# A change to a kernel

A Trainium2 kernel in raw Bass. Each change is traced through the code before it is run; then its result is given, and at the end why.

## The inputs

From the reference program:

~~~python
kernel_name = 'mk_cond_seq_d2_seqx_r4_04f29e'
~~~

The reference program's inputs, by name, type and shape:

~~~text
x: float32 [8, 512, 256]
itok_B_0_7: int32 [8]
itok_B_34_63: int32 [8]
fside_Bx16xSxS_0: float32 [8, 16, 512, 512]
mask_Bx1xSxS_bk0: bool [8, 1, 512, 512]
L0_cond_Wi: float32 [8, 256, 1024]
L0_cond_bi: float32 [8, 1024]
L0_cond_Wo: float32 [8, 1024, 256]
L0_cond_bo: float32 [8, 256]
L0_cond_gamma: float32 [8, 256]
L0_cond_beta: float32 [8, 256]
L1_cond_W_ada: float32 [256, 512]
L1_cond_b_ada: float32 [512]
L1_cond_Wq: float32 [256, 256]
L1_cond_bq: float32 [256]
L1_cond_Wk: float32 [256, 256]
L1_cond_bk: float32 [256]
L1_cond_Wv: float32 [256, 256]
L1_cond_bv: float32 [256]
L1_cond_Wo: float32 [256, 256]
L1_cond_bo: float32 [256]
L1_cond_W1: float32 [256, 1024]
L1_cond_b1: float32 [1024]
L1_cond_W2: float32 [1024, 256]
L1_cond_b2: float32 [256]
L1_cond_g2: float32 [256]
L1_cond_beta2: float32 [256]
~~~

## The kernel

This version passes the check below. Parts that the changes do not touch are left out, as marked.

~~~python
from contextlib import ExitStack
import concourse.bass as bass
from concourse import mybir
F32 = mybir.dt.float32
F32R = mybir.dt.float32r
BF16 = mybir.dt.bfloat16
I32 = mybir.dt.int32
U8 = mybir.dt.uint8
ALU = mybir.AluOpType
ACT = mybir.ActivationFunctionType
AX = mybir.AxisListType
B, S, D, I, H, HD = 8, 512, 256, 1024, 16, 16
NT = S // 128
NK = D // 128
NM = I // 128
VW = HD + 1
# ... lines 17 to 28 stand in the diff
MIX = [0, 1, 1, 1, 1, 1, 2, 2, 1, 1, 1, 1, 1, 1, 0]
SIDE_A, SIDE_C = (1, 3), (1, 2, 3)
PI = 3.1415925
class Port:
    def __init__(self, e):
        self.e, self.passed = e, {}
    def wait_ge(self, sem, n):
        if n > self.passed.get(sem.name, 0):
            self.e.wait_ge(sem, n)
            self.passed[sem.name] = n
# ... lines 39 to 42 left out
def bc(a, n):
    return a.unsqueeze(1).broadcast_to([128, n, D])
def advance(steps, n):
    for _ in range(n):
        if next(steps, "end") == "end":
            return
# ... lines 49 to 59 stand in the diff
def evacs(n):
    full, rest = divmod(max(n + 1 - ALONE, 0), 5)
    a = min(n + 1, ALONE) + full * len(ON_ACT) + sum(i < rest for i in ON_ACT)
    return a, n + 1 - a
def on_pool(u):
    return u >= BY_PE and u % 4 != 3
def masks(u, half):
    return 2 * sum(on_pool(i) for i in range(u)) + half + 1
def program(nc, x, x_t, itok, tstep, bias, mask, Wi, bi, Wo0, bo0, gam, bet, Wada, bada, Wq, bq, Wk, bk, Wv, bv,
            Wo, bo, W1, b1, W2, b2, g2, be2, ident, freqs, out):
    with ExitStack() as ctx:
        def sem(name):
            return ctx.enter_context(nc.semaphore(name))
        def dram(name, shape, dt):
            return nc.dram_tensor(name, shape, dt, kind="Internal").ap()
        def sbuf(stack, name, shape, dt=F32):
            return stack.enter_context(nc.sbuf_tensor(f"t_{name}", shape, dt))
        def psum(stack, name, shape):
            return stack.enter_context(nc.psum_tensor(name, shape, F32))
        sc_qk = dram("sc_qk", [B, 2, 128, 3, NK, S], F32)
        sc_v = dram("sc_v", [B, 128, NT, H * VW], F32)
# ... lines 81 to 83 left out
        d_id, d_it, d_c, d_w, d_xt, d_wi, d_wo, d_v, d_ss, d_ssb = (sem(f"d_{n}") for n in ("id", "it", "c", "w", "xt", "wi", "wo", "v", "ss", "ssb"))
        d_wi0 = [sem(f"d_wi0{i}") for i in range(4)]
        d_x, d_s, d_bi, d_p, d_x2 = ([sem(f"d_{n}{i}") for i in range(2)] for n in ("x", "s", "bi", "p", "x2"))
        d_b = [sem(f"d_b{i}") for i in range(NB)]
        d_q, d_m, d_vb, d_o = ([sem(f"d_{n}{i}") for i in range(2)] for n in ("q", "m", "vb", "o"))
        d_cw, d_rb = sem("d_cw"), sem("d_rb")
        d_l, d_r, d_out = ([sem(f"d_{n}{i}") for i in range(2)] for n in ("l", "r", "out"))
        p_hid, p_down, p_x2T, p_q, p_v, p_emb = (sem(f"p_{n}") for n in ("hid", "down", "x2T", "q", "v", "emb"))
        a_gelu, a_hTh, a_xTh, a_wih, a_woh, a_x2Th, a_qh, a_wsm, a_sin = (
            sem(f"a_{n}") for n in ("gelu", "hTh", "xTh", "wih", "woh", "x2Th", "qh", "wsm", "sin"))
# ... lines 94 to 100 stand in the diff
        g_M, g_dn, g_n, g_cw = (sem(f"g_{n}") for n in ("M", "dn", "n", "cw"))
        p_cT, p_prj, p_lT, p_up, p_dn = (sem(f"p_{n}") for n in ("cT", "prj", "lT", "up", "dn"))
        a_cTh, a_lTh, a_gel2, a_fTh = (sem(f"a_{n}") for n in ("cTh", "lTh", "gel2", "fTh"))
        v_cTl, v_lTl, v_x3, v_hl, v_fTl, v_os = (sem(f"v_{n}") for n in ("cTl", "lTl", "x3", "hl", "fTl", "os"))
        g_xbo, g_x3b = sem("g_xbo"), sem("g_x3b")
        base = ctx.enter_context(ExitStack())
        idf = sbuf(base, "idf", [128, 128])
        idb = sbuf(base, "idb", [128, 128], BF16)
        half = sbuf(base, "half", [128, NT])
        na, nr = ([sbuf(base, f"{n}{i}", [128, NT]) for i in range(2)] for n in ("na", "nr"))
        with ExitStack() as st:
            psH = [psum(st, f"psH{i}", [128, 512]) for i in range(NH)]
            psO = psum(st, "psO", [128, NT, D])
            psQ = [psum(st, f"psQ{i}", [128, 512]) for i in range(2)]
            wi_f, wo_f = sbuf(st, "wi_f", [128, NK, I]), sbuf(st, "wo_f", [128, NM, D])
            wi_s = [sbuf(st, f"wi{n}", [128, NK, I], F32R) for n in "hl"]
            xt = sbuf(st, "xt", [128, NK, S])
            xT = [sbuf(st, f"xT{n}", [128, NK, S], F32R) for n in "hl"]
            wo_s = [sbuf(st, f"wo{n}", [128, NM, D], F32R) for n in "hl"]
            hT = [sbuf(st, f"hT{n}", [128, NM, S], F32R) for n in "hl"]
# ... lines 121 to 125 left out
            bis = [sbuf(st, f"bi{i}", [128, NM]) for i in range(2)]
            ob = [sbuf(st, f"ob{i}", [128, 3, D]) for i in range(2)]
            xb = [sbuf(st, f"xb{i}", [128, NT, D]) for i in range(2)]
            r1, y1 = sbuf(st, "r1", [128, NT, D]), sbuf(st, "y1", [128, NT, D])
            x2T = [sbuf(st, f"x2T{n}", [128, NK, S], F32R) for n in "hl"]
# ... lines 131 to 136 left out
            v17 = sbuf(st, "v17", [128, NT, H, VW])
            parts = [sbuf(st, f"parts{i}", [128, 2, NK, S]) for i in range(2)]
            wstage = {"q": y1, "k": r1, "v": xb[1]}
            wad, bad, emo = parts[0][:, 0, :, :], parts[1][0:B, 0, 0, :], parts[1][0:B, 0, 1, :]
        with ExitStack() as st:
# ... lines 142 to 159 stand in the diff
            cr = sbuf(st, "cr", [128, NT, H, VW])
            den = cr[:, :, :, HD]
            cx = sbuf(st, "cx", [128, NT, D])
            ws = {"o": (Wo, NK, D), "1": (W1, NK, I), "2": (W2, NM, D)}
            wl = {n: [sbuf(st, f"cw{n}{p}", [128, k, w], F32R) for p in "hl"] for n, (_, k, w) in ws.items()}
            rb, b1c = sbuf(st, "rb", [128, 4, D]), sbuf(st, "b1c", [128, NM])
            wf = sbuf(st, "wf", [128, 512])
        with ExitStack() as st:
            psX2 = psum(st, "psX2", [128, NK, 512])
            psA2 = psum(st, "psA2", [128, NT, D])
            psH2 = [psum(st, f"psH2{i}", [128, 512]) for i in range(2)]
            psO2 = psum(st, "psO2", [128, NT, D])
            ccs, cxs = [sbuf(st, "cin1", [128, NT, D])], [sbuf(st, "rin1", [128, NT, D])]
            cT = [sbuf(st, f"cT{n}", [128, NK, S], F32R) for n in "hl"]
            lT = [sbuf(st, f"lT{n}", [128, NK, S], F32R) for n in "hl"]
            chf = [sbuf(st, f"chf{i}", [128, S]) for i in range(3)]
            fT = [sbuf(st, "chTh", [128, NM, S], F32R)]
            x3 = [sbuf(st, f"x3{i}", [128, NT, D]) for i in range(2)]
# ... lines 178 to 184 stand in the diff
            hl = [sbuf(st, f"hl{i}", [128, NT, D]) for i in range(2)]
            os_.append(sbuf(st, "os1", [128, NT, D]))
        def qk_bank(b, n, mt):
            return psH[mt] if n and b < B - 2 else psQ[mt]
        w_chunks, load_w_at, split_w_at, at = {}, {}, {}, 100
# ... lines 190 to 194 left out
        def sync_program(e):
            P = Port(e)
            def load(signal, dst, src):
                e.dma_start(dst, src).then_inc(signal, 16)
            load(d_id, idf[:, :], ident)
            load(d_it, itk[:, :], itok.rearrange("(a b) -> a b", a=1))
            load(d_xt, xt[:, :, :], kpn(x_t[0]))
            load(d_c, tsb[:, :], tstep.rearrange("(a b) -> a b", a=1).broadcast_to([128, B]))
# ... lines 203 to 209 left out
            def load_small(b):
                for n, a in enumerate((bo0, gam, bet)):
                    load(d_s[b % 2], ob[b % 2][:, n, :], a[ix(b), :].broadcast_to([128, D]))
            def load_x(b):
                load(d_x[b % 2], xs[b % 2][:, :, :], rows(x[b]))
            for i in range(4):
                sl = slice(i * I // 4, (i + 1) * I // 4)
# ... lines 217 to 223 left out
            load(d_w, bad, bada.rearrange("(a n) -> a n", a=1).broadcast_to([B, 2 * D]))
            load(d_w, bqk[:, 0, :], bq)
            load(d_w, bqk[:, 1, :], bk)
            load(d_w, bvb[:, :], bv.rearrange("(a n) -> a n", a=1).broadcast_to([128, D]))
# ... lines 228 to 235 left out
            def next_xt(b):
                if b < B:
                    if b == 1:
                        P.wait_ge(v_xT0, 1)
                    P.wait_ge(g_xTl, b - 1)
                    load(d_xt, xt[:, :, :], kpn(x_t[b]))
            def next_wi(b):
                if b < B:
                    P.wait_ge(v_wi0, 2)
                    P.wait_ge(g_wil, b + 1)
                    load(d_wi, wi_f[:, :, :], Wi[ix(b), :, :].rearrange("e (k p) i -> p (e k) i", p=128))
            def next_wo(b):
                if b < B:
                    P.wait_ge(v_wo0, 2)
                    P.wait_ge(g_wol, b + 1)
                    load(d_wo, wo_f[:, :, :], Wo0[ix(b), :, :].rearrange("e (m p) n -> p (e m) n", p=128))
            def next_x(b):
                if b < B:
                    P.wait_ge(g_xb, b - 1)
# ... lines 255 to 259 left out
            def next_small(b):
                if b < B:
                    P.wait_ge(v_y1, b - 1)
                    P.wait_ge(g_xb, b - 1)
                    load_small(b)
            def store_part(b, n, a):
                P.wait_ge(v_ql, 4 * b + 2 * n + 2)
                dst = sc_qk[b, n].rearrange("p i k s -> p i (k s)")
                src = parts[n][:, :, :, :].rearrange("p c k s -> p c (k s)")
                if n == 0 and a == 0:
                    load(d_p[n], dst[:, 0:2, :], src[:, 0:1, :].broadcast_to([128, 2, NK * S]))
                elif n == 0:
                    load(d_p[n], dst[:, 2:3, :], src[:, 1:2, :])
                elif a == 0:
                    load(d_p[n], dst[:, 0:2, :], src[:, 0:2, :])
                else:
                    load(d_p[n], dst[:, 2:3, :], src[:, 0:1, :])
# ... lines 277 to 292 left out
            next_wi(2)
            P.wait_ge(v_emo, 1)
            load(d_ss, sc_ss[:, :], emo)
            P.wait_ge(d_ss, 16)
            load(d_ssb, ss[:, :, :], sc_ss.unsqueeze(0).broadcast_to([128, B, 2 * D]))
# ... lines 298 to 314 stand in the diff
            def load_v(b):
                P.wait_ge(d_v, 16 * (b + 1))
                P.wait_ge(p_pv, 4 * (b - 1))
                load(d_vb[b % 2], vs[b % 2][:, :, :, :].rearrange("p t h v -> p t (h v)"), sc_v[b])
            def first_attention_loads():
                P.wait_ge(g_wil, B + 1)
                load_bias(0)
                P.wait_ge(g_wol, B + 1)
                load_bias(1)
# ... lines 324 to 329 stand in the diff
                next_x(i + 2)
                next_bi(i + 2)
                next_small(i + 1)
                next_xt(i + 2)
                next_wi(i + 2)
# ... lines 335 to 341 left out
            def first_stage_over():
                P.wait_ge(v_v, 4 * B)
                P.wait_ge(v_ql, 4 * B)
                P.wait_ge(v_x2Tl, NK * B)
            def attention_loads(n):
                nonlocal nextb
                while nextb < min(UNITS, n // NT + NB) and n >= 4 * (nextb - NB) + 3 + LAG + 1:
# ... lines 349 to 352 left out
                if n == 88:
                    first_stage_over()
# ... lines 355 to 363 left out
                    if wd > 512:
                        load(d_cw, wf[:, :], kpn(a)[:, c * 512 // wd, c * 512 % wd:c * 512 % wd + 512])
                    else:
                        load(d_cw, wf[:, :].rearrange("p (k n) -> p k n", n=wd), kpn(a)[:, c * 512 // wd:(c + 1) * 512 // wd, :])
                if n == 90:
# ... lines 369 to 378 stand in the diff
                    load_v(n // 64 + 1)
                if n == N - 7:
                    P.wait_ge(p_T, N - 12)
                    load_ctx(0)
                    load_x2(0)
                m = n - LAG - CLAG - 2 - 3 * PSTEP - SLAG
                if 0 <= m < N and m % 64 == 63:
# ... lines 386 to 393 left out
            P.wait_ge(p_down, NT * B)
            for u in range(2, NB):
                load_bias(u)
            nextb, at = NB, 0
# ... lines 398 to 414 left out
            while at <= N + LAG - 1:
                attention_loads(at)
                at += 1
            P.wait_ge(p_T, N)
            load_ctx(1)
            load_x2(1)
            while at < N + 40:
# ... lines 422 to 438 left out
            for i in range(2):
                hs = slice(2 * i, 2 * i + 2)
                P.wait_ge(v_os, B + i)
                load(d_out[(B - 1) % 2], rows(out[B - 1])[:, hs, :], os_[(B - 1) % 2][:, hs, :])
            P.wait_ge(d_out[0], 16 * B // 2)
            P.wait_ge(d_out[1], 16 * (B // 2 + 1))
        def tensor_program(e):
            P = Port(e)
            def mm3(dst, pairs, signal, each=()):
                last = 3 * len(pairs) - 1
                for i, (lh, rh) in enumerate(pairs):
                    for w in each[i:i + 1]:
                        P.wait_ge(*w)
                    for j, (a, c) in enumerate(((0, 0), (0, 1), (1, 0))):
                        n = 3 * i + j
                        ins = e.matmul(dst, lh[a], rh[c], start=n == 0, stop=n == last)
                ins.then_inc(signal, 1)
            def hidden(b, m):
                ms = slice(m * 128, (m + 1) * 128)
                if b == 0:
                    P.wait_ge(v_wi0, m // 4 + 1)
                    P.wait_ge(g_wil, m // 4 + (m // 2) % 2)
                    P.wait_ge(v_xT0, 1)
                else:
                    P.wait_ge(g_wil, b + 2)
                    P.wait_ge(g_xTl, b)
# ... lines 465 to 467 left out
                mm3(psH[m % NH][:, :], [([w[:, kk, ms] for w in wi_s], [z[:, kk, :] for z in xT]) for kk in range(NK)], p_hid)
            def down(b, t):
                ts = slice(t * 128, (t + 1) * 128)
                if b == 0:
                    P.wait_ge(v_wo0, 2)
                    P.wait_ge(g_wol, 2)
                else:
                    P.wait_ge(g_wol, b + 2)
                P.wait_ge(v_r1, b)
                mm3(psO[:, t, :], [([z[:, m, ts] for z in hT], [w[:, m, :] for w in wo_s]) for m in range(NM)], p_down,
                    each=[(v_hTl, 8 * b + m + 1) for m in range(NM)])
            def turn_x2(b):
# ... lines 480 to 482 left out
                for kk in range(NK):
                    P.wait_ge(v_v, 4 * b - 2 + 2 * kk)
                    for t in range(NT):
                        ins = e.transpose(psQ[kk][:, t * 128:(t + 1) * 128], x2[b % 2][:, t, kk * 128:(kk + 1) * 128], idf[:, :])
                    ins.then_inc(p_x2T, 1)
            def qkv(b):
                for n, w in enumerate("qk"):
                    for mt in range(NK):
                        ms = slice(mt * 128, (mt + 1) * 128)
# ... lines 492 to 497 left out
                        mm3(qk_bank(b, n, mt)[:, :], [([u[:, kk, ms] for u in wsm[w]], [z[:, kk, :] for z in x2T]) for kk in range(NK)], p_q)
                        yield
                for half in range(2):
                    for t in (2 * half, 2 * half + 1):
                        ts = slice(t * 128, (t + 1) * 128)
                        P.wait_ge(v_wsm, 3)
                        P.wait_ge(v_ql, 4 * b + half + 1 + (0 if b < B - 2 else NK))
                        mm3(psQ[half][:, (t % 2) * D:(t % 2 + 1) * D],
                            [([z[:, kk, ts] for z in x2T], [u[:, kk, :] for u in wsm["v"]]) for kk in range(NK)], p_v)
                    yield
            def embedding():
                P.wait_ge(v_exr, 1)
                P.wait_ge(d_w, 128)
                for c in range(2):
                    ins = e.matmul(psQ[0][0:B, :], em[:, 6, c * B:(c + 1) * B], wad[:, c, :], start=c == 0, stop=c == 1)
                ins.then_inc(p_emb, 1)
            def first_stage():
                for i in range(B):
                    for m in range(NM):
# ... lines 517 to 525 left out
            def first_stage_end():
                for _ in qkv(B - 2):
                    yield
                yield
                turn_x2(B - 1)
                yield
                for _ in qkv(B - 1):
# ... lines 533 to 562 stand in the diff
                a, v = evacs(16 * gi + 15)
                P.wait_ge(a_ev, a)
                P.wait_ge(v_ev, v)
                P.wait_ge(d_vb[b % 2], 16 * (b // 2 + 1))
                P.wait_ge(v_C, gi)
                P.wait_ge(v_vz, 1)
                for g in range(4):
                    u = 4 * gi + g
                    ins = e.matmul(psV[32 * g:32 * g + VW, :], vs[b % 2][:, kk, u % H, :], pt[u % NP][:, kk, :], start=kk == 0, stop=kk == NT - 1)
                if kk == NT - 1:
                    ins.then_inc(p_pv, 1)
            def turn_c_out(gi):
                P.wait_ge(a_cv, gi + 1)
                for t in range(NT):
# ... lines 577 to 593 stand in the diff
                        context(m // 16, kk)
                m = n - LAG - CLAG - 2 - 3 * PSTEP
                if 0 <= m < N and m % 16 == 15:
                    turn_c_out(m // 16)
            def turn(src, signal):
                for kk in range(NK):
                    for t in range(NT):
                        ins = e.transpose(psX2[:, kk, t * 128:(t + 1) * 128], src[:, t, kk * 128:(kk + 1) * 128], idf[:, :])
                ins.then_inc(signal, 1)
# ... lines 603 to 612 left out
            def project(b, t):
                ts = slice(t * 128, (t + 1) * 128)
# ... lines 615 to 617 left out
                mm3(psA2[:, t, :], [([z[:, kk, ts] for z in (lT if b == 1 else cT)], [u[:, kk, :] for u in wl["o"]]) for kk in range(NK)], p_prj)
            def up(b, m):
                ms = slice(m * 128, (m + 1) * 128)
# ... lines 621 to 623 left out
                mm3(psH2[m % 2][:, :], [([w[:, kk, ms] for w in wl["1"]], [z[:, kk, :] for z in lT]) for kk in range(NK)], p_up)
            def down2(b, t):
                ts = slice(t * 128, (t + 1) * 128)
                P.wait_ge(g_cw, 9)
                P.wait_ge(v_os, b)
                mm3(psO2[:, t, :], [([z[:, m, ts] for z in fT], [w[:, m, :] for w in wl["2"]]) for m in range(NM)], p_dn,
                    each=[(v_fTl, 8 * b + m + 1) for m in range(NM)])
# ... lines 631 to 643 left out
            while at <= N + LAG - 1:
                attention(at)
                at += 1
            P.wait_ge(v_max, N)
            turn_c(0)
            while at <= N + LAG + CLAG + 3 * PSTEP - 1:
                attention(at)
                at += 1
            P.wait_ge(a_ev, evacs(N - 1)[0])
            P.wait_ge(v_ev, evacs(N - 1)[1])
# ... lines 654 to 656 left out
            while at < N + 40:
# ... lines 658 to 663 left out
            for b in range(B):
                for m in range(NM):
# ... lines 666 to 676 left out
        def scalar_program(e):
            P = Port(e)
            def copy(dst, src, signal):
                e.activation(dst, src, ACT.Copy).then_inc(signal, 1)
            def split_xt(b):
                P.wait_ge(d_xt, 16 * (b + 1))
                P.wait_ge(p_hid, 8 * b)
                for h in range(1):
                    copy(xT[0][:, :, :], xt[:, :, :], a_xTh)
            def split_wi(b):
                if b == 0:
                    for i in range(4):
                        sl = slice(i * I // 4, (i + 1) * I // 4)
                        P.wait_ge(d_wi0[i], 16)
                        copy(wi_s[0][:, :, sl], wi_f[:, :, sl], a_wih)
                else:
                    P.wait_ge(d_wi, 16 * b)
                    P.wait_ge(p_hid, 8 * b)
                    copy(wi_s[0][:, :, :], wi_f[:, :, :], a_wih)
            def split_wo0():
                P.wait_ge(d_wo, 16)
                for i in range(4):
                    sl = slice(i * D // 4, (i + 1) * D // 4)
                    copy(wo_s[0][:, :, sl], wo_f[:, :, sl], a_woh)
# ... lines 701 to 704 left out
            def hidden(b, m):
                f = psH[m % NH]
                k = 8 * b + m
                P.wait_ge(p_hid, k + 1)
                P.wait_ge(d_bi[b % 2], 16 * (b // 2 + 1))
                e.activation(f[:, :], f[:, :], ACT.Gelu, bias=bis[b % 2][:, m:m + 1]).then_inc(a_gelu, 1)
                P.wait_ge(a_gelu, k + 1)
                P.wait_ge(p_down, NT * b)
                copy(hT[0][:, m, :], f[:, :], a_hTh)
            def turn_x2(b):
                for kk in range(NK):
                    P.wait_ge(p_x2T, NK * b + kk + 1)
                    P.wait_ge(p_v, 4 * b)
                    copy(x2T[0][:, kk, :], psQ[kk][:, :], a_x2Th)
            def qkv(b):
                for n in range(2):
                    for mt in range(NK):
# ... lines 722 to 725 left out
                        e.activation(parts[n][:, 0, mt, :].bitcast(F32R), qk_bank(b, n, mt)[:, :], ACT.Identity, bias=bqk[:, n, mt:mt + 1]).then_inc(a_qh, 1)
                        yield
                for half in range(2):
# ... lines 729 to 737 left out
            def first_stage():
                split_xt(0)
                split_wi(0)
                for i in range(B):
                    for m in range(NM):
# ... lines 743 to 756 left out
            def first_stage_end():
                for _ in qkv(B - 2):
                    yield
                yield
                turn_x2(B - 1)
                yield
                for _ in qkv(B - 1):
# ... lines 764 to 781 stand in the diff
                copy(cv[:, :], psV[:, :], a_cv)
            def read_mask(b, t):
                P.wait_ge(d_m[b % 2], 16 * (b // 2 + 1))
                if b > 1:
                    P.wait_ge(p_sc, 64 * (b - 1))
                    P.wait_ge(g_M, masks(16 * (b - 1) - 2, 1))
                e.activation(mb[b % 2][:, t, :], mk[:, t, :], ACT.Copy, scale=NEG).then_inc(a_mb, 1)
            def split_w(w, c):
                cs = slice(c * 512, (c + 1) * 512)
                P.wait_ge(d_cw, 16 * (w_chunks[w] + c + 1))
                copy(wl[w][0].rearrange("p k n -> p (k n)")[:, cs], wf[:, :], a_cw)
            def attention(n):
                if n in split_w_at:
                    split_w(*split_w_at[n])
                if n < N and n // 64 + 1 < B and n % 4 == 1 and 33 <= n % 64 < 49:
                    read_mask(n // 64 + 1, n % 64 // 4 - 8)
                if 0 <= n - LAG < N and evac_on_act(n - LAG):
                    evac(n - LAG)
                if 0 <= n - XLAG < N:
                    exps(n - XLAG)
                m = n - LAG - CLAG - PSTEP * (NT - 1)
                if 0 <= m < N and m % 16 == 15:
                    context_out(m // 16)
            def turn_c(b):
# ... lines 806 to 808 left out
                copy((lT if b == 1 else cT)[0][:, :, :], psX2[:, :, :], a_cTh)
            def turn_l(b):
# ... lines 811 to 813 left out
                copy(lT[0][:, :, :], psX2[:, :, :], a_lTh)
            def up(b, m):
# ... lines 816 to 820 left out
                e.activation(f[:, :], psH2[m % 2][:, :], ACT.Gelu_apprx_sigmoid, bias=b1c[:, m:m + 1]).then_inc(a_gel2, 1)
                P.wait_ge(a_gel2, k + 1)
                P.wait_ge(p_dn, NT * b)
                copy(fT[0][:, m, :], f[:, :], a_fTh)
# ... lines 825 to 838 left out
            while at <= N + LAG - 1:
# ... lines 840 to 842 left out
            while at <= N + LAG + CLAG + 3 * PSTEP - 1:
# ... lines 844 to 848 left out
            while at < N + 40:
# ... lines 850 to 852 left out
            for b in range(B):
                for m in range(NM):
# ... lines 855 to 859 left out
        def vector_program(e):
            P = Port(e)
            chained = 0
            def chain(ins):
                nonlocal chained
                chained += 1
                ins.then_inc(v_ch, 1)
                return chained
            def low(dst, src, high, signal):
                e.tensor_tensor(dst, src, high.bitcast(F32), ALU.subtract).then_inc(signal, 1)
            def layernorm(src, dst, st, mv, rs, scale, shift, source, ready, varied, rooted, signal):
                P.wait_ge(*source)
                for t in range(NT):
                    k = chain(e.bn_stats(st[:, t, :], src[:, t, :]))
                    yield
                P.wait_ge(v_ch, k)
                for t in range(NT):
                    ins = e.bn_aggr(mv[:, t, :], st[:, t, :])
                    if t < NT - 1:
                        chain(ins)
                ins.then_inc(varied[0], 1)
# ... lines 881 to 883 left out
                for t in range(NT):
                    k = chain(e.scalar_tensor_tensor(out=dst[:, t, :], in0=src[:, t, :], scalar=mv[:, t, 0:1], in1=scale, op0=ALU.subtract, op1=ALU.mult))
# ... lines 886 to 888 left out
                for t in range(NT):
                    ins = e.scalar_tensor_tensor(out=dst[:, t, :], in0=dst[:, t, :], scalar=rs[:, t:t + 1], in1=shift, op0=ALU.mult, op1=ALU.add)
                    if t < NT - 1:
                        chain(ins)
                    else:
                        ins.then_inc(signal, 1)
                    yield
            def embedding():
                e_, n_, r_, w_ = (em[:, i, 0:B] for i in range(4))
                sc_ = [em[:, 4, 0:B], em[:, 4, B:2 * B]]
                def step(ins):
                    P.wait_ge(v_ch, chain(ins))
# ... lines 901 to 915 left out
                for c in range(2):
                    step(e.tensor_scalar(n_, e_, 0.15915494309189535, 0.25 * c, ALU.mult, ALU.add))
                    step(e.tensor_scalar(n_, n_, 12582912.0, None, ALU.add))
                    step(e.tensor_scalar(n_, n_, -12582912.0, None, ALU.add))
                    yield
                    step(e.scalar_tensor_tensor(out=r_, in0=n_, scalar=-6.28125, in1=e_, op0=ALU.mult, op1=ALU.add))
                    step(e.scalar_tensor_tensor(out=r_, in0=n_, scalar=-0.0019350051879882812, in1=r_, op0=ALU.mult, op1=ALU.add))
                    step(e.scalar_tensor_tensor(out=r_, in0=n_, scalar=-3.0199159819e-07, in1=r_, op0=ALU.mult, op1=ALU.add))
                    yield
                    if c:
                        step(e.tensor_scalar(r_, r_, 1.5707963267948966, None, ALU.add))
                    e.tensor_scalar(sc_[c], r_, PI, -PI, ALU.min, ALU.max).then_inc(v_ang, 1)
                P.wait_ge(d_w, 128)
                bad1 = chain(e.tensor_scalar(bad[:, 0:D], bad[:, 0:D], 1.0, None, ALU.add))
# ... lines 930 to 932 left out
                step(e.tensor_scalar(ex, ex, 1.0, None, ALU.add))
# ... lines 934 to 938 left out
                e.tensor_tensor(emo, psQ[0][0:B, :], bad, ALU.add).then_inc(v_emo, 1)
# ... lines 940 to 949 left out
            def turn_x2(b):
                for kk in range(NK):
                    P.wait_ge(a_x2Th, NK * b + kk + 1)
                    low(x2T[1][:, kk, :], psQ[kk][:, :], x2T[0][:, kk, :], v_x2Tl)
            def split_wo(b):
                if b == 0:
                    for i in (0, 2):
                        sl = slice(i * D // 4, (i + 1) * D // 4)
                        P.wait_ge(a_woh, i + 1)
                        low(wo_s[1][:, :, sl], wo_f[:, :, sl], wo_s[0][:, :, sl], v_wo0)
                else:
                    P.wait_ge(d_wo, 16 * (b + 1))
                    P.wait_ge(p_down, NT * b)
                    e.tensor_copy(wo_s[0][:, :, :], wo_f[:, :, :]).then_inc(v_woh, 1)
            def norms(b):
                o, z = ob[b % 2], x2[b % 2]
                P.wait_ge(g_xb, b + 1)
                P.wait_ge(p_down, NT * (b + 1))
                P.wait_ge(v_wsm, 3)
                e.tensor_tensor(r1[:, :, :], psO[:, :, :], xb[b % 2][:, :, :], ALU.add).then_inc(v_r1, 1)
# ... lines 970 to 978 left out
            def qkv(b):
                for n in range(2):
                    for mt in range(NK):
                        yield
                        P.wait_ge(a_qh, 4 * b + 2 * n + mt + 1)
                        e.scalar_tensor_tensor(out=parts[n][:, 1, mt, :].bitcast(F32R), in0=qk_bank(b, n, mt)[:, :], scalar=bqk[:, n, mt:mt + 1], in1=parts[n][:, 0, mt, :],
                                               op0=ALU.add, op1=ALU.subtract).then_inc(v_ql, 1)
                for half in range(2):
                    for t in (2 * half, 2 * half + 1):
                        P.wait_ge(p_v, 4 * b + 2 * half + 2)
                        P.wait_ge(d_v, 16 * b)
                        P.wait_ge(d_w, 128)
                        e.tensor_tensor(v17[:, t, :, 0:HD], psQ[half][:, (t % 2) * D:(t % 2 + 1) * D].rearrange("p (h d) -> p h d", d=HD),
                                        bvb[:, :].rearrange("p (h d) -> p h d", d=HD), ALU.add).then_inc(v_v, 1)
                    yield
            def first_stage():
                P.wait_ge(a_xTh, 1)
                low(xT[1][:, :, :], xt[:, :, :], xT[0][:, :, :], v_xT0)
                for i in (0, 2):
                    sl = slice(i * I // 4, (i + 1) * I // 4)
                    P.wait_ge(a_wih, i + 1)
                    low(wi_s[1][:, :, sl], wi_f[:, :, sl], wi_s[0][:, :, sl], v_wi0)
                e.memset(v17[:, :, :, HD:VW], 1.0).then_inc(v_one, 1)
                for i in range(B):
                    side = norms(i - 1) if i else embedding()
                    advance(side, 1 if i else 0)
                    for m in range(NM):
# ... lines 1006 to 1021 left out
            def first_stage_end():
# ... lines 1023 to 1026 left out
                    yield
                drain(side)
                turn_x2(B - 1)
                yield
                steps = qkv(B - 1)
                for n in range(7):
# ... lines 1033 to 1063 stand in the diff
                P.wait_ge(g_n, b)
                hs = slice(4 * hg, 4 * hg + 4)
                e.tensor_copy(cr[:, :, hs, 0:HD], psC[:, :, :, 0:HD])
                e.reciprocal(cr[:, :, hs, HD], psC[:, :, :, HD]).then_inc(v_C, 1)
            def attention(n):
# ... lines 1069 to 1075 stand in the diff
                if 0 <= n - LAG < N and not evac_on_act(n - LAG):
                    evac(n - LAG)
                m = n - LAG - CLAG - 2 - 3 * PSTEP
                if 0 <= m < N and m % 16 == 15:
                    context_out(m // 16)
            def turn_c(b):
                P.wait_ge(a_cTh, b + 1)
                dst = lT if b == 1 else cT
                low(dst[1][:, :, :], psX2[:, :, :], dst[0][:, :, :], v_cTl)
# ... lines 1085 to 1087 left out
            def residual(b):
# ... lines 1089 to 1091 left out
                e.tensor_tensor(x3[b % 2][:, :, :], psA2[:, :, :], cxs[b % 2][:, :, :], ALU.add).then_inc(v_x3, 1)
# ... lines 1093 to 1100 left out
            def store(b):
# ... lines 1102 to 1104 left out
                e.tensor_tensor(os_[b % 2][:, :, :], psO2[:, :, :], x3[b % 2][:, :, :], ALU.add).then_inc(v_os, 1)
            def store_last():
                b = B - 1
                for i in range(2):
                    hs = slice(2 * i, 2 * i + 2)
# ... lines 1110 to 1112 left out
                    e.tensor_tensor(os_[b % 2][:, hs, :], psO2[:, hs, :], x3[b % 2][:, hs, :], ALU.add).then_inc(v_os, 1)
            P.wait_ge(d_id, 16)
            e.tensor_copy(idb[:, :], idf[:, :]).then_inc(v_idb, 1)
# ... lines 1116 to 1131 left out
            while at <= N + LAG - 1:
# ... lines 1133 to 1135 left out
            while at <= N + LAG + CLAG + 3 * PSTEP - 1:
# ... lines 1137 to 1142 left out
            while at < N + 40:
                attention(at)
                at += 1
            for b in range(B):
# ... lines 1147 to 1152 left out
                for m in range(NM):
# ... lines 1154 to 1165 left out
        def gpsimd_program(e):
            P = Port(e)
            rooted = 1
            def low(dst, src, high, signal):
                e.tensor_tensor(dst, src, high.bitcast(F32), ALU.subtract).then_inc(signal, 1)
            def root(dst, mv, eps, varied, signal):
                nonlocal rooted
                P.wait_ge(*varied)
                e.tensor_scalar(dst[:, :], mv[:, :, 1], eps, None, ALU.add).then_inc(g_pw, 1)
                rooted += 1
                P.wait_ge(g_pw, rooted)
                e.tensor_tensor(dst[:, :], dst[:, :], half[:, :], ALU.pow).then_inc(signal, 1)
            def split_wo(b):
                if b == 0:
                    for i in (1, 3):
                        sl = slice(i * D // 4, (i + 1) * D // 4)
                        P.wait_ge(a_woh, i + 1)
                        low(wo_s[1][:, :, sl], wo_f[:, :, sl], wo_s[0][:, :, sl], g_wol)
                else:
                    P.wait_ge(v_woh, b)
                    P.wait_ge(p_down, NT * b)
                    low(wo_s[1][:, :, :], wo_f[:, :, :], wo_s[0][:, :, :], g_wol)
            def add_bo(b):
# ... lines 1189 to 1193 left out
                e.tensor_tensor(xb[b % 2][:, :, :], xs[b % 2][:, :, :], bc(ob[b % 2][:, 0, :], NT), ALU.add).then_inc(g_xb, 1)
            def split_xt(b):
                P.wait_ge(a_xTh, b + 1)
                P.wait_ge(p_hid, 8 * b)
                low(xT[1][:, :, :], xt[:, :, :], xT[0][:, :, :], g_xTl)
            def split_wi(b):
                P.wait_ge(a_wih, 4 + b)
                P.wait_ge(p_hid, 8 * b)
                low(wi_s[1][:, :, :], wi_f[:, :, :], wi_s[0][:, :, :], g_wil)
            def first_stage():
                for i in (1, 3):
                    sl = slice(i * I // 4, (i + 1) * I // 4)
                    P.wait_ge(a_wih, i + 1)
                    low(wi_s[1][:, :, sl], wi_f[:, :, sl], wi_s[0][:, :, sl], g_wil)
# ... lines 1208 to 1214 left out
                        split_wi(i + 1)
                    if i:
                        root(rs[1], mv[1], 1e-5, (v_var2, i), g_rs2)
            def add_mask(u):
                b = u // H
# ... lines 1220 to 1227 stand in the diff
                low(wl[w][1].rearrange("p k n -> p (k n)")[:, cs], wf[:, :], wl[w][0].rearrange("p k n -> p (k n)")[:, cs], g_cw)
            def divide(b):
                P.wait_ge(v_na, 2 * b + 2)
                e.tensor_tensor(na[b % 2][:, :], na[b % 2][:, :], nr[b % 2][:, :], ALU.mult).then_inc(g_dn, 1)
                P.wait_ge(g_dn, 2 * b + 1)
                P.wait_ge(v_C, 4 * (b + 1))
                e.tensor_tensor(den, den, na[b % 2][:, :].unsqueeze(2).broadcast_to([128, NT, H]), ALU.mult).then_inc(g_dn, 1)
                P.wait_ge(g_dn, 2 * b + 2)
                P.wait_ge(d_o[(b - 1) % 2], 16 * ((b + 1) // 2))
                e.tensor_tensor(cx[:, :, :].rearrange("p t (h d) -> p t h d", d=HD), cr[:, :, :, 0:HD],
                                den.unsqueeze(3).broadcast_to([128, NT, H, HD]), ALU.mult).then_inc(g_n, 1)
            def attention(n):
                nonlocal nextm
                while nextm < min(UNITS, n // NT + 3) and (nextm < H or n >= 64 * (nextm // H) - 15):
                    if on_pool(nextm):
# ... lines 1243 to 1246 left out
                m = n - LAG - CLAG - 2 - 3 * PSTEP
                if 0 <= m < N and m % 64 == 63:
                    divide(m // 64)
            def add_bo2(b):
                P.wait_ge(d_r[b % 2], 16 * (b // 2 + 1))
                P.wait_ge(d_rb, 80)
                e.tensor_tensor(cxs[b % 2][:, :, :], cxs[b % 2][:, :, :], bc(rb[:, 0, :], NT), ALU.add).then_inc(g_xbo, 1)
            def add_b2(b):
                P.wait_ge(v_hl, b + 1)
# ... lines 1256 to 1261 stand in the diff
            while at <= N + LAG - 1:
                attention(at)
                at += 1
            add_bo2(0)
            while at <= N + LAG + CLAG + 3 * PSTEP - 1:
# ... lines 1267 to 1271 left out
            while at < N + 40:
# ... lines 1273 to 1302 left out
def kernel(**inputs):
    import numpy as np
# ... lines 1305 to 1308 left out
    def give(name, a):
        arrays[name] = a
        args.append(nc.dram_tensor(name, a.shape, mybir.dt.from_np(a.dtype), kind="ExternalInput").ap())
    for name in _INS:
        a = np.ascontiguousarray(inputs[name])
# ... lines 1314 to 1320 stand in the diff
    a = np.ascontiguousarray(np.swapaxes(np.asarray(inputs["x"]), 1, 2))
    arrays["in_x_t"] = a
    args.insert(1, nc.dram_tensor("in_x_t", a.shape, F32, kind="ExternalInput").ap())
    give("ident", np.eye(128, dtype=np.float32))
    step = np.float32(-np.log(10000.0) / 127)
    give("freqs", np.exp(np.arange(128, dtype=np.float32) * step).astype(np.float32).reshape(128, 1))
    args.append(nc.dram_tensor("out_0", (B, S, D), F32, kind="ExternalOutput").ap())
# ... lines 1328 to 1330 left out
~~~

## The check

Each version is built for the chip and then run in the instruction-level simulator with its race detector on. The run must end, and the outputs must be finite and agree with the reference within bounds. A version can fail by a data race, a semaphore race, a deadlock, NaN or inf, wrong values, a read of memory that it has not written, or a refusal by the build. The simulator fills memory that was never written with NaN and refuses most reads of bytes that still belong to an earlier tile.

## Change 1, to the kernel above

~~~diff
--- before.py
+++ after.py
@@ -17,12 +17,11 @@
 PT = 16 * 2
 NEG = -1.0e30
 KR = 3 * HD
-HALF = 64
 UNITS = B * H
 N = UNITS * NT
-NB, NP, NS, EARLY, MORE = 5, 8, 3, 5, 24
+NB, NP, NS, EARLY, MORE = 6, 8, 3, 5, 21
 NH = 4
-LAG, XLAG, PSTEP, CLAG, SLAG, FIRST = 5, 1, 4, 2, 12, 20
+LAG, XLAG, PSTEP, CLAG, SLAG, FIRST = 4, 1, 4, 2, 12, 20
 ON_ACT = (0, 2, 4)
 ALONE, BY_PE = 25, 6
 FIRST_TILES = 3
@@ -49,11 +48,9 @@
 def drain(steps):
     for _ in steps:
         pass
-def place(n):
-    return 2 * (n // 8) + n % 2, n % 8 // 2
-def score_bank(n):
-    return n % 3 if n < MORE else (n - MORE + 3) % 4
-def score_depth(n):
+def turned_bank(n):
+    return n % 3 if n < MORE else (n - MORE - 1) % 4
+def turned_depth(n):
     return 3 if n < MORE else 4
 def evac_on_act(n):
     return n < ALONE or n % 5 in ON_ACT
@@ -94,7 +91,7 @@
         v_idb, v_hTl, v_woh, v_wi0, v_wo0, v_xT0, v_x2Tl, v_r1, v_y1, v_x2, v_ql, v_v, v_wsm, v_bq, v_one, v_ang, v_exr, v_emo, v_ch = (
             sem(f"v_{n}") for n in ("idb", "hTl", "woh", "wi0", "wo0", "xT0", "x2Tl", "r1", "y1", "x2", "ql", "v", "wsm", "bq", "one", "ang", "exr", "emo", "ch"))
         v_var1, v_var2, v_var3, g_pw, g_rs1, g_rs2, g_rs3 = (sem(n) for n in ("v_var1", "v_var2", "v_var3", "g_pw", "g_rs1", "g_rs2", "g_rs3"))
-        g_wil, g_wol, g_xTl, g_xb = (sem(f"g_{n}") for n in ("wil", "wol", "xTl", "xb"))
+        g_wil, g_wol, g_xTl, g_xb, g_z = (sem(f"g_{n}") for n in ("wil", "wol", "xTl", "xb", "z"))
         p_sc, p_T, p_pv, p_ct = (sem(f"p_{n}") for n in ("sc", "T", "pv", "ct"))
         a_exp, a_ev, a_cv, a_mb, a_cw = (sem(f"a_{n}") for n in ("exp", "ev", "cv", "mb", "cw"))
         v_max, v_ev, v_C, v_na, v_vz = (sem(f"v_{n}") for n in ("max", "ev", "C", "na", "vz"))
@@ -142,18 +139,17 @@
             psS = [psum(st, f"psS{i}", [128, 512]) for i in range(3)]
             psT = [psum(st, f"psT{i}", [128, NT, 128]) for i in range(3)]
             psV = psum(st, "psV", [128, 512])
-            psS.append(psum(st, "psS3", [128, 512]))
+            psT.append(psum(st, "psT3", [128, NT, 128]))
             psC = psV.rearrange("p (t g d) -> p t g d", t=NT, g=4)
             bt = [sbuf(st, f"bt{i}", [128, NT, S]) for i in range(2)]
-            qs, ks = [sbuf(st, "qs0", [128, 4, S])], [sbuf(st, "ks0", [128, 4, S])]
+            qs = [sbuf(st, f"qs{i}", [128, 2, 2, S]) for i in range(2)]
+            ks = [sbuf(st, f"ks{i}", [128, 2, S]) for i in range(2)]
             mk, mb = sbuf(st, "mk", [128, NT, S], U8), [sbuf(st, "mb0", [128, NT, S], BF16)]
             vs = [sbuf(st, "vs0", [128, NT, H, VW])]
             bt += [sbuf(st, f"bt{i}", [128, NT, S]) for i in range(2, NB)]
             nm = sbuf(st, "nm", [128, 16])
             pt = [sbuf(st, f"pt{i}", [128, NT, S]) for i in range(EARLY)]
             pt += [sbuf(st, f"pt{i}", [128, NT, S]) for i in range(EARLY, NP)]
-            qs.append(sbuf(st, "qs1", [128, 4, S]))
-            ks.append(sbuf(st, "ks1", [128, 4, S]))
             mb.append(sbuf(st, "mb1", [128, NT, S], BF16))
             vs.append(sbuf(st, "vs1", [128, NT, H, VW]))
             cv = sbuf(st, "cv", [128, 512])
@@ -178,7 +174,7 @@
             os_ = [sbuf(st, "os0", [128, NT, D])]
             warm = sbuf(st, "warm", [128, NM])
             cstt, cmv, crs = sbuf(st, "cstt", [128, NT, 6]), sbuf(st, "cmv", [128, NT, 2]), sbuf(st, "crs", [128, NT])
-            sbuf(st, "clear", [128, 16])
+            sbuf(st, "clear", [128, 16 + 2048])
             ccs.insert(0, sbuf(st, "cin0", [128, NT, D]))
             cxs.insert(0, sbuf(st, "rin0", [128, NT, D]))
             fT.append(sbuf(st, "chTl", [128, NM, S], F32R))
@@ -298,17 +294,20 @@
             def load_bias(u):
                 if u >= NB:
                     P.wait_ge(p_T, 4 * (u - NB) + 4)
-                load(d_b[u % NB], bt[u % NB][:, :, :], bias[u // H, u % H // 2, u % 2])
+                load(d_b[u % NB], bt[u % NB][:, :, :], bias[u // H, u % H])
             def load_qk(n):
-                b, half = divmod(n, 2)
-                P.wait_ge(p_sc, 32 * (n - 1))
-                if b < 2 or n < 4:
+                b, part = divmod(n, 4)
+                P.wait_ge(g_z, n % 2 + 1)
+                P.wait_ge(p_sc, 16 * (n - 1))
+                if b < 2:
                     for w in range(2):
                         P.wait_ge(d_p[w], PT * (b + 1))
-                for dst, w in ((qs, 0), (ks, 1)):
-                    src = sc_qk[b, w, :, :, half, :].rearrange("(h g d) i s -> g (d i) h s", g=2, d=HD)
-                    for g in range(2):
-                        load(d_q[n % 2], dst[n % 2][HALF * g:HALF * g + KR, :, :], src[g])
+                js = slice(part % 2 * 2, part % 2 * 2 + 2)
+                for g in range(2):
+                    src = sc_qk[b, 0, :, :, part // 2, :].rearrange("(j g d) i s -> g (d i) j s", g=2, d=HD)
+                    load(d_q[n % 2], qs[n % 2][KR * g:KR * g + KR, :, g, :], src[g][:, js, :])
+                src = sc_qk[b, 1, :, :, part // 2, :].rearrange("(j g d) i s -> (g d i) j s", g=2, d=HD)
+                load(d_q[n % 2], ks[n % 2][0:2 * KR, :, :], src[:, js, :])
             def load_mask(b):
                 P.wait_ge(a_mb, NT * b)
                 load(d_m[b % 2], mk[:, :, :], mask[b])
@@ -324,6 +323,8 @@
                 P.wait_ge(p_hid, NM * B)
                 load_mask(0)
                 load_qk(0)
+                load_qk(1)
+                P.wait_ge(p_down, NT * B)
                 load_v(0)
             for i in range(1, B):
                 next_wo(i + 1)
@@ -369,10 +370,10 @@
                     for i, a in enumerate((bo, g2, be2, b2)):
                         load(d_rb, rb[:, i, :], a.rearrange("(a n) -> a n", a=1).broadcast_to([128, D]))
                     load(d_rb, b1c[:, :], b1)
-                if n < N and n % 32 == (4 if n > 32 else FIRST) and n // 32 + 1 < 2 * B:
-                    if n // 32 == 0:
-                        first_stage_over()
-                    load_qk(n // 32 + 1)
+                if n == FIRST:
+                    first_stage_over()
+                if 16 < n < N and n % 16 == 4 and n // 16 + 1 < 4 * B:
+                    load_qk(n // 16 + 1)
                 if n < N and n % 64 == (22 if n < 64 else 12) and n // 64 + 1 < B:
                     load_mask(n // 64 + 1)
                 if n < N and n % 64 == 28 and n // 64 + 1 < B:
@@ -533,30 +534,28 @@
                     yield
                 yield
             def scores(n):
-                (u, t), c = place(n), n // 4
+                u, t = divmod(n, NT)
                 b, h = divmod(u, H)
-                g = u // 8
-                P.wait_ge(v_max, n + 1 - score_depth(n + 1) + 1)
-                if not on_pool(c):
+                g = u // 4
+                s = psS[n % NS][:, :]
+                P.wait_ge(v_max, n - NS + 1)
+                if not on_pool(u):
                     P.wait_ge(a_mb, NT * (b + 1))
                     P.wait_ge(v_idb, 1)
-                    for i in range(2):
-                        e.matmul(psS[score_bank(n + i)][:, :], idb[:, :], mb[b % 2][:, t, :], start=True, stop=False)
-                P.wait_ge(d_q[g % 2], 64 * (g // 2 + 1))
-                for i in range(2):
-                    r = slice(HALF * i, HALF * i + KR)
-                    e.matmul(psS[score_bank(n + i)][:, :], qs[g % 2][r, h % 8 // 2, t * 128:(t + 1) * 128].bitcast(F32R), ks[g % 2][r, h % 8 // 2, :].bitcast(F32R),
-                             start=on_pool(c), stop=True).then_inc(p_sc, 1)
+                    e.matmul(s, idb[:, :], mb[b % 2][:, t, :], start=True, stop=False)
+                P.wait_ge(d_q[g % 2], 48 * (g // 2 + 1))
+                e.matmul(s, qs[g % 2][0:2 * KR, u % 4 // 2, u % 2, t * 128:(t + 1) * 128].bitcast(F32R), ks[g % 2][0:2 * KR, u % 4 // 2, :].bitcast(F32R),
+                         start=on_pool(u), stop=True).then_inc(p_sc, 1)
             def turn_p(n):
-                u, t = divmod(n, 4)
+                u, t = divmod(n, NT)
                 P.wait_ge(v_r1, B)
                 P.wait_ge(a_exp, n + 1)
-                if n >= 3:
-                    a, v = evacs(n - 3)
+                if n >= turned_depth(n):
+                    a, v = evacs(n - turned_depth(n))
                     P.wait_ge(a_ev, a)
                     P.wait_ge(v_ev, v)
                 for kk in range(NT):
-                    ins = e.transpose(psT[n % 3][:, kk, :], bt[u % NB][:, t, kk * 128:(kk + 1) * 128], idf[:, :])
+                    ins = e.transpose(psT[turned_bank(n)][:, kk, :], bt[u % NB][:, t, kk * 128:(kk + 1) * 128], idf[:, :])
                 ins.then_inc(p_T, 1)
             def context(gi, kk):
                 b = gi // 4
@@ -577,17 +576,14 @@
                     ins = e.transpose(psC[:, t, :, :].rearrange("p a c -> p (a c)"), cv[:, t * 128:(t + 1) * 128], idf[:, :])
                 ins.then_inc(p_ct, 1)
             def attention(n):
-                if n % 2:
-                    return
                 if n == 0:
                     P.wait_ge(v_ql, 4 * (B - 2))
-                if n == 20:
+                if n == 19:
                     P.wait_ge(v_v, NT * B)
                 if n < N:
                     scores(n)
-                for m in (n - LAG, n - LAG + 1):
-                    if 0 <= m < N:
-                        turn_p(m)
+                if 0 <= n - LAG < N:
+                    turn_p(n - LAG)
                 for kk in range(NT):
                     m = n - LAG - CLAG - PSTEP * kk
                     if 0 <= m < N and m % 16 == 15:
@@ -764,18 +760,18 @@
                     yield
                 yield
             def exps(n):
-                p = bt[n // 4 % NB][:, n % 4, :]
+                p = bt[n // NT % NB][:, n % NT, :]
                 P.wait_ge(v_max, n + 1)
                 e.activation(p, p, ACT.Exp, bias=nm[:, n % 16:n % 16 + 1], scale=-1.0).then_inc(a_exp, 1)
             def evac(n):
-                u, t = place(n)
+                u, t = divmod(n, NT)
                 P.wait_ge(p_T, n + 1)
                 if u >= NP:
                     P.wait_ge(p_pv, (u - NP) // 4 + 1)
                 elif u >= EARLY:
                     P.wait_ge(v_v, NT * B)
                     P.wait_ge(v_ql, 4 * B)
-                copy(pt[u % NP][:, :, t * 128:(t + 1) * 128], psT[n % 3][:, :, :], a_ev)
+                copy(pt[u % NP][:, :, t * 128:(t + 1) * 128], psT[turned_bank(n)][:, :, :], a_ev)
             def context_out(gi):
                 P.wait_ge(p_pv, gi + 1)
                 P.wait_ge(p_ct, gi)
@@ -1033,31 +1029,31 @@
                     advance(steps, 1)
                     yield
             def read_any(b):
-                P.wait_ge(v_max, 64 * b + 2 * NT - 1)
+                P.wait_ge(v_max, 64 * b + NT)
                 P.wait_ge(g_n, b - 1)
-                e.tensor_scalar(na[b % 2][:, :], nm[:, 0:2 * NT:2], -0.5 * NEG, None, ALU.is_lt).then_inc(v_na, 1)
+                e.tensor_scalar(na[b % 2][:, :], nm[:, 0:NT], -0.5 * NEG, None, ALU.is_lt).then_inc(v_na, 1)
                 P.wait_ge(v_na, 2 * b + 1)
                 e.reciprocal(nr[b % 2][:, :], na[b % 2][:, :]).then_inc(v_na, 1)
             def scores(n):
-                u, t = divmod(n, 4)
-                s = psS[score_bank(n)][:, :]
+                u, t = divmod(n, NT)
+                s = psS[n % NS][:, :]
                 P.wait_ge(p_sc, n + 1)
                 P.wait_ge(d_b[u % NB], 16 * (u // NB + 1))
                 if on_pool(u):
                     P.wait_ge(g_M, masks(u, t // 2))
                 P.wait_ge(a_exp, n - 15)
-                if n % 64 >= 16 and n % 16 < 2 * NT:
+                if n % 64 >= 16 and n % 16 < NT:
                     P.wait_ge(v_na, 2 * (n // 64) + 1)
                 e.tensor_tensor_reduce(bt[u % NB][:, t, :], s, bt[u % NB][:, t, :], -1.0, 3.0e38, ALU.add, ALU.min, nm[:, n % 16:n % 16 + 1]).then_inc(v_max, 1)
             def evac(n):
-                u, t = place(n)
+                u, t = divmod(n, NT)
                 P.wait_ge(p_T, n + 1)
                 if u >= NP:
                     P.wait_ge(p_pv, (u - NP) // 4 + 1)
                 elif u >= EARLY:
                     P.wait_ge(v_v, NT * B)
                     P.wait_ge(v_ql, 4 * B)
-                e.tensor_copy(pt[u % NP][:, :, t * 128:(t + 1) * 128], psT[n % 3][:, :, :]).then_inc(v_ev, 1)
+                e.tensor_copy(pt[u % NP][:, :, t * 128:(t + 1) * 128], psT[turned_bank(n)][:, :, :]).then_inc(v_ev, 1)
             def context_out(gi):
                 b, hg = divmod(gi, 4)
                 P.wait_ge(p_ct, gi + 1)
@@ -1069,7 +1065,7 @@
                 if n == 19:
                     P.wait_ge(v_v, NT * B)
                     e.memset(psV[:, :], 0.0).then_inc(v_vz, 1)
-                if n < N and n % 64 == 11:
+                if n < N and n % 64 == 7:
                     read_any(n // 64)
                 if n < N:
                     scores(n)
@@ -1220,8 +1216,8 @@
                 P.wait_ge(d_b[u % NB], 16 * (u // NB + 1))
                 P.wait_ge(a_mb, NT * (b + 1))
                 for i in range(2):
-                    hs, t = slice(2 * i, 2 * i + 2), u % 2 * 2 + i
-                    e.tensor_tensor(bt[u % NB][:, hs, :], bt[u % NB][:, hs, :], mb[b % 2][:, t:t + 1, :].broadcast_to([128, 2, S]), ALU.add).then_inc(g_M, 1)
+                    hs = slice(2 * i, 2 * i + 2)
+                    e.tensor_tensor(bt[u % NB][:, hs, :], bt[u % NB][:, hs, :], mb[b % 2][:, hs, :], ALU.add).then_inc(g_M, 1)
             def split_w(w, c):
                 cs = slice(c * 512, (c + 1) * 512)
                 P.wait_ge(a_cw, w_chunks[w] + c + 1)
@@ -1256,6 +1252,9 @@
                 e.tensor_tensor(x3[b % 2][:, :, :], x3[b % 2][:, :, :], bc(rb[:, 3, :], NT), ALU.add).then_inc(g_x3b, 1)
             e.memset(half[:, :], -0.5).then_inc(g_pw, 1)
             first_stage()
+            P.wait_ge(p_hid, NM * B)
+            for q in qs:
+                e.memset(q[:, :, :, :], 0.0).then_inc(g_z, 1)
             nextm, at = 0, 0
             root(rs[0], mv[0], 1e-12, (v_var1, B), g_rs1)
             root(rs[1], mv[1], 1e-5, (v_var2, B), g_rs2)
@@ -1314,7 +1313,7 @@
         if name.startswith("mask"):
             a = np.ascontiguousarray(a.reshape(B, NT, 128, S).transpose(0, 2, 1, 3))
         if name.startswith("fside"):
-            a = np.ascontiguousarray(a.reshape(B, H // 2, 2, 2, 2, 128, S).transpose(0, 1, 3, 5, 4, 2, 6).reshape(B, H // 2, 2, 128, NT, S))
+            a = np.ascontiguousarray(a.reshape(B, H, NT, 128, S).transpose(0, 1, 3, 2, 4))
         if name in _COLS:
             a = np.ascontiguousarray(np.swapaxes(a.reshape(a.shape[:-1] + (-1, 128)), -1, -2))
         give(f"in_{name}", a)
~~~

### Trace

1. Hunks in order.
- Constants: NB 5 to 6, MORE 24 to 21, LAG 5 to 4, `HALF` gone.
- `place` and `score_bank` go; `turned_bank` and `turned_depth` come.
- New semaphore `g_z`.
- PSUM: `psS3` becomes `psT3`.
- SBUF: qs becomes two [128,2,2,512], ks two [128,2,512], and bt5 is added.
- `clear` grows by 8192 bytes.
- `load_bias` indexes per head.
- `load_qk` works per four heads, with three DMAs and a `g_z` wait.
- `first_attention_loads` gains `load_qk(1)` and a `p_down` wait.
- The qk load schedule, PE scores, `turn_p` and attention change.
- Evacuations use n//4; `read_any` uses columns 0:4; the Pool mask uses `hs`.
- Pool gains two memsets, and the host bias layout changes.

2. Do q and k rows match? `sc_qk[b,0,:,:,part//2,:]` is [128,3,512], and 128 splits as j=4, g=2, d=16. (d i) merges to 48 rows, because the d stride is three i strides. q for g=1 lands in partitions 48..95, column g=1. k takes (g d i), 96 rows, in the same order. Head 5 is part 1, js 2:4, j=0, g=1; the score reads `qs[1][0:96, 0, 1, ..]` and `ks[1][0:96, 0, :]`, since 5//4=1. The j chosen in DRAM is 2, and heads 4 and 5 of the kk are j=2. The values agree.

3. Who writes the other 48 rows of each q column? `e.memset(q[:, :, :, :], 0.0).then_inc(g_z, 1)` does, and `P.wait_ge(g_z, n % 2 + 1)` precedes the DMA: n=0 waits for 1, n=1 for 2. Later loads write only their own rows, so the zeros persist. k rows are all loaded, hence finite. Rows 96..127 are never read. Moving and stationary operands both start at partition 0 with K=96 and 512 moving columns, which is legal. A Pool memset into SBUF is legal.

4. Could the memset hit live first-stage data? qs0 and qs1 lie at bytes 16384..32768 after base, over `wi_s`. The last reader is hidden(B-1,7), and `P.wait_ge(p_hid, NM * B)` stands before the memset. ks at 32768..40960 lies over xt and xT high, read by the splits and hidden; the same wait in Sync covers it.

5. Counts for qk. Each group posts 3x16=48 on `d_q[g%2]`; PE waits 48*(g//2+1). Group 2 waits `d_q[0]` for 96. Its load needs `p_sc` >= 16, which is group 0 finished, so no two groups on one semaphore are in flight together. Group 31 is loaded at n=484, since 484//16+1=31, with `p_sc` >= 480. Group 2 is loaded at n=20 and used at 32. No cycle appears: p_sc 16g is reached before group g+1 is needed.

6. Score banks. scores(n) writes bank n%3 after v_max >= n-2, which means tile n-3 has been read. n=3 waits for 1, n=511 for 509. The mask matmul has start=True and the product start=False for non-Pool units; for Pool units the product starts. That is one group per bank at a time.

7. Turned banks. n=20 uses bank 2; 21 gives (-1)%4=3, 22 gives 0, 23 gives 1, 24 gives 2. Depth 4 makes 22 wait for evacuation 18 (bank 0), 23 for 19, 24 for 20, and 25 for 21 in bank 3. The formula closes, including the switch. psT3 is the eighth bank, formerly psQ1. Its first write is turn_p(21) at n=25, after PE attention(19) has waited `v_v` for NT*B. So the last Vector reads of psQ1 are over.

8. Third-stage banks. psX2 covers psS0 and psS1, and `P.wait_ge(v_max, N)` precedes turn_c. psA2, psH2 and psO2 cover psS2, psT0..2, psV and psT3. The printed waits on `evacs(N - 1)` precede their use, and psT3 is included because evacuations are counted in order.

9. Bias slots. Unit 6 overwrites bt0 with `p_T` >= 4, that is unit 0 turned. NB=6 gives 16*(u//6+1) on d_b. Host order [B,H,128,NT,S] matches `bias[u // H, u % H]`. The Pool add on halves `hs` uses the mask of the same tiles, and `masks(u, t // 2)` is awaited by Vector.

10. `read_any`: at n=7 columns 0..3 hold tiles 0..3, with v_max >= 4. Tile 16 rewrites column 0 only after v_na. The guard n%16 < 4 covers exactly these columns.

11. pt reuse: unit 8 tile 32 is evacuated at step 36 and needs p_pv 1, posted by PE at step 15+4+2+12=33. Unit 12 needs p_pv 2, posted at 49, before step 52. Context(0) begins at step 21 and waits for evacuation 15, whose transpose was issued at 19. No deadlock follows.

12. SBUF total between bt1 and mb1: before, qs0 and ks0 16384, bt2..4 24576, qs1 and ks1 16384, in all 57344. After: qs and ks 24576, bt2..5 32768, again 57344. Nothing later moves, and the growth of `clear` in the third stack stays far below the attention total.

13. Late overlap: cin0 lies near 67824..71920 and rin0 up to 76016, in bt2 and bt3 (64512..80896). Their last units are 122 and 123. `P.wait_ge(p_T, N - 12)` gives 500, so units up to 124 are turned. The +8192 in `clear` tracks this shift. cT lies on bt1 (unit 127), written only after PE's turn_c, which follows every turn_p in PE order. hl and os1 reach bt5, nm and pt0, all dead by the up stage.

14. Early overlap is the open place. pt0..4 move up 16 KiB to 97344..138304, while `EARLY` stays 5. turn_p(15) and later follow the PE wait on `v_v`, so units 4 and up are covered, while units 0..3 partly rest on `v_r1` and on PE order. Do pt2 and pt3 (113728..130112) meet x2T while qkv(B-1) reads it? x2T starts at 116800 plus the size of lines 121 to 125, which are left out. That cannot be settled from the print.

15. mb0 moves to 43008..47104, whose upper part lies over `wo_s[0]` (45056 on). The first read_mask calls on Scalar are in lines left out. vs0 also covers wo_s, and the new `P.wait_ge(p_down, NT * B)` before `load_v(0)` orders it.

16. Does Sync blocking on g_z stall the first stage? Pool reaches the memset after root for i=7, needing v_var2 7, which is norms(B-2) in Vector's last iteration. Sync already waits p_hid NM*B at this spot. No printed cycle appears.

17. Weighing: indices, banks, counts and zero rows all close. The riskiest new access is the q column with zeroed rows, closed by `P.wait_ge(g_z, n % 2 + 1)`. What remains is a possible data race in early pt or mb0 bytes against x2T or wo_s, resting on unseen lines. The forecast is a pass, with a race as the likeliest alternative.

Verdict before the run: it passes the check (chance of passing: 69 in 100).

### Result

The version failed with a data race.

~~~text
RaceCondition: Single-core race (core 0)
READ(t_woh) without proper synchronization with prior op WRITE(t_mb0) which is Activation instruction #196, but this READ is only synchronized with Activation instructions through #191.
Prior Instruction I-9783 : ACT Activation out=[dt.bfloat16@t_mb0_set+1024:[[2048, 128], [1, 512]]] in=[dt.uint8@t_mk_set+1024:[[2048, 128], [1, 512]], 0, -1000000000000000000000000000000, 0] func=ActivationFunctionType.Copy  update:S[a_mb]++1
Current Instruction I-2501 :  PE Matmult wait:S[v_r1]>=7 out=[dt.float32@psO_set:[[1024, 128], [1, 256]]] in=[dt.float32r@t_woh_set:[[2048, 128], [1, 256]], dt.float32r@t_hTh_set:[[4096, 128], [1, 128]]] start_tensor_calc=True stop_tensor_calc=False tile_size=(128, 128) tile_position=(0, 0) 
~~~

## Trying a fix

Step 15 of the trace already found this fault: `t_mb0+1024` elements is byte 45056, where `t_woh` starts. Activation #196 writes mask tile 2 there while PE instruction I-2501, waiting `v_r1` >= 7 in `down(7, 0)`, is ordered only after Activation #191.

~~~diff
--- before.py
+++ after.py
@@ -144,6 +144,6 @@
             bt = [sbuf(st, f"bt{i}", [128, NT, S]) for i in range(2)]
             qs = [sbuf(st, f"qs{i}", [128, 2, 2, S]) for i in range(2)]
+            mk, mb = sbuf(st, "mk", [128, NT, S], U8), [sbuf(st, "mb0", [128, NT, S], BF16)]
             ks = [sbuf(st, f"ks{i}", [128, 2, S]) for i in range(2)]
-            mk, mb = sbuf(st, "mk", [128, NT, S], U8), [sbuf(st, "mb0", [128, NT, S], BF16)]
             vs = [sbuf(st, "vs0", [128, NT, H, VW])]
             bt += [sbuf(st, f"bt{i}", [128, NT, S]) for i in range(2, NB)]
@@ -324,6 +324,6 @@
                 load_mask(0)
                 load_qk(0)
+                P.wait_ge(p_down, NT * B)
                 load_qk(1)
-                P.wait_ge(p_down, NT * B)
                 load_v(0)
             for i in range(1, B):
~~~

After base, mk and mb0 return to 32768..38912, their place before the change. ks0 takes 38912..43008 under the `p_hid` wait; ks1 takes 43008..47104, over `wo_s[0]`, and its load now follows `p_down` 32. The total and every later address stay. Sync already stopped at that wait, so no new cycle is seen. The open risk is a hidden race of the early pt tiles, which moved up 16 KiB. Chance of passing: 72 in 100.

The patched version passed the check.

The run confirms the cure under the simulator's check; the patched version was not run on a chip. The swap of `mk`, `mb0` and `ks` and the later `load_qk(1)` passed together, so neither is proven alone. What is given up: the second q and k load can no longer overlap the last down matmuls. The forecast's worry about the early pt tiles did not show as a race.

## Why change 1 failed

The rule that decides comes from the message: a read must be synchronized with the prior write. Here the read belongs to the earlier stage and needs the weights, so it is the write that has to wait for it. `read_mask(0, t)` waits only on `d_m[0]`, whose load follows `p_hid`. Before the change that sufficed, since `mb0` lay over `xt` and `xT[0]`, whose readers end by that count. The Trainium skill's overview calls unsynchronized concurrent access a real hazard, so a chip could multiply by mask bytes in place of weights; not run.

The trace in hindsight. Step 15 found the right overlap, then left it at the unseen place of the first call, and the trace forecast a pass. The printed waits needed following instead, from `read_mask` back to Sync's `load_mask(0)`, which stands before the new `p_down` wait. Those waits give no order after the last down matmuls. Scalar's own order around the first calls, in left-out lines, could still have given one, and only the message shows that it does not. The same step noticed that `vs0` needs `p_down` over the same buffer, and did not ask it of `mb0`. Step 17 weighed the race as a mere remainder. In the patched version `ks1` lies there instead, and its load does have that wait.

Steps 13 and 14 place the later tiles too high: `vs0` is 4352 bytes, from 4*16*17*4. So bt2 starts at 51456, and cin0 and rin0 (67840..76032) lie in bt4. The last unit there is 124, still covered by `P.wait_ge(p_T, N - 12)`. pt0..4 are 84288..125248, and pt3 ends at 117056. Step 13's `hl` and `os1` therefore do not reach bt5 or nm: `chTl` (76032..92416) does, while `hl` (92416..100608) lies over the last 64 bytes of pt0 and over pt1, and `os1` (100608..104704) over pt1 and pt2. The 16 KiB shift was right. No run names a fault there.

To carry over. When buffers of a later stage are moved or resized over an earlier stage's memory, list for each moved buffer the old tensor beneath it, and check that the waits or explicit drains that its first writer stands behind in its engine's order reach that tensor's last use (`p_down` for `wo_s`, not `p_hid`).
